# A change to a kernel

A Trainium2 kernel in Tile. Each change is traced through the code before it is run; then its result is given, and at the end why.

## The inputs

From the reference program:

~~~python
kernel_name = 'mk_decoder_postln_d1_seqx_r8_9e42a9'
~~~

The reference program's inputs, by name, type and shape:

~~~text
x: float32 [8, 128, 512]
ctx_4096: float32 [8, 128, 512]
L0_attn_scales_q: float32 [4, 4096]
L0_attn_scales_k: float32 [4, 1024]
L0_attn_scales_v: float32 [4, 1024]
L0_attn_scales_o: float32 [32, 512]
L0_attn_qw_q: int32 [512, 4096]
L0_attn_qw_k: int32 [512, 1024]
L0_attn_qw_v: int32 [512, 1024]
L0_attn_qw_o: int32 [4096, 512]
L0_xattn_Wq: float32 [512, 512]
L0_xattn_bq: float32 [512]
L0_xattn_Wk: float32 [512, 512]
L0_xattn_bk: float32 [512]
L0_xattn_Wv: float32 [512, 512]
L0_xattn_bv: float32 [512]
L0_ffn_weight: float32 [512, 512]
L0_ffn_lora_A: float32 [8, 512, 16]
L0_ffn_lora_B: float32 [8, 16, 512]
L0_ffn_gw1: float32 [32, 512]
L0_ffn_gb1: float32 [32]
L0_ffn_ln_gamma: float32 [32]
L0_ffn_ln_beta: float32 [32]
L0_ffn_gw2: float32 [8, 32]
L0_ffn_gb2: float32 [8]
~~~

## The kernel

This version passes the check below. Parts that the changes do not touch are left out, as marked.

~~~python
import math
from contextlib import ExitStack
import concourse.bass as bass
import concourse.tile as tile
from concourse import mybir
from concourse.bass import ts
from concourse.masks import make_causal_mask, make_identity
from concourse._compat import with_exitstack
F32 = mybir.dt.float32
F32R = mybir.dt.float32r
BF16 = mybir.dt.bfloat16
I32 = mybir.dt.int32
AF = mybir.ActivationFunctionType
ALU = mybir.AluOpType
AX = mybir.AxisListType
PSUM = bass.MemoryType.PSUM
P = 128
B, S, D = 8, 128, 512
N = B * S
KT = D // P
NH, NKV, HD = 32, 8, 128
REP = NH // NKV
COLS = (REP + 2) * HD
ZERO = 8.0
XH, XD = 16, 32
NE, R, TOPK = 8, 16, 2
GH = 4 * NE
FW = D + NE * R + GH
CAPACITY = int(3.0 * N / NE)
ALPHA = 1.0 / R
EPS = 1e-5
NEG = -1e30
HALF = 4
HN = HALF * S
LOAD = 10
OTHERS = {mybir.EngineType.DVE, mybir.EngineType.Activation, mybir.EngineType.Pool}
ORDERED = OTHERS | {mybir.EngineType.PE}
LEAD = 2
PROBS_AT = (24, 28)
AHEAD = 12
O_AT = (11, 13, 23, 25)
W_AT = (16, 17, 18, 23)
X_AT = (14, 15, 16, 17)
RAMP = 11
XL_ON = 'gvgv'
VALUES_FIRST = 12
VALUES_AT = (3, 3, 3, 3, 3, 3, 2)
SCORE_BANKS = ('sc', 'tr', 'av', 'po', 'proj', 'proj')
EARLY_AT = 8
POPS = 2
LATE_GROUPS = (4, 4)
SUM_ORDER = (0, 1, 2)
DIRECT = (6,)
FACTORS_AT = (1, 2)
WEIGH0_ON = 'vvgg'
WEIGH1_ON = 'vvgg'
LADD_AT = 4
GSUM_ON = 'g'
AV_SEQ = 'LENAXJfBWWfKffPWWGHhh'
GATES = ((0, 4, 'tr'), (4, 2, 'sc'), (6, 1, 'po'), (7, 1, 'tr'))
GATE_IN = 5
LATE_SOFT = 6
EVACUATE = (5, 6, 7)
EVACUATE_ON = 'a'
LAST = (0, 1, 3, 4, 5, 2, 6, 7)
AGAIN = ((0, 'av'), (1, 'po'))
END_SEQ = 'ffffffXfffkeNElffPwwfffgofGhTTffOTTffcfhCrrttussWFtFftUtFFDFDFDFDFDDDD'
TURNS = (1, 1, 2, 2, 2)
LOW_ON = 'vggg'
SOFT_ON = 'v'
EARLY_TURNS = ((0, 0, 3, 'av'), (0, 3, 3, 'po'), (1, 0, 3, 'av'), (1, 3, 3, 'po'))
APPLY_ON = 'ppppppav'
WEIGH_ON = 'vvgg'
FIRST_WEIGHED = (2, 0, 3, 1)
SEQUENCE = 'TppApOVpOpOp'
WINDOW = (8, 7, 6, 3)
D_PL = 2
D_CL = 3
D_EXP = 3
D_NORM = 6
D_COS = 4
D_SIN = 10
D_Q = 10
D_ACC = 0
D_STAT = 3
D_POW = 3
D_APPLY = 8
D_W = 6
D_OH = 3
D_OL = 6
D_VT = 6
S_PL = 3
S_CL = 5
S_EXP = 3
S_NORM = 7
S_COS = 3
S_SIN = 10
S_Q = 10
S_ACC = 0
S_W = 6
S_OH = 3
S_OL = 8
S_VT = 6
S_LOAD = 11
STARTING = 1
DELAYS = {
# ... lines 107 to 120 left out
FC = 'vvvvvvvvvv'
FQ = 'vgggvggggv'
FS = 'gvvvvvvvvv'
FO = 'gggg'
# ... lines 125 to 127 left out
FIRST_ON = {"cos": FC, "q": FQ, "sin": FS, "ol": FO}
THEN_ON = {"cos": "v", "q": "g", "sin": "g", "ol": "g"}
BANKS = {"proj": 4, "sc": 1, "tr": 1, "av": 1, "po": 1}
def f32(ap):
    return ap.bitcast(F32)
@with_exitstack
def decoder_kernel(ctx: ExitStack, tc: tile.TileContext, a: dict, out: bass.AP):
    nc = tc.nc
    const = ctx.enter_context(tc.tile_pool(name="const", bufs=1))
    stat = ctx.enter_context(tc.tile_pool(name="stat", bufs=4))
    banks = ctx.enter_context(tc.tile_pool(name="banks", bufs=1, space=PSUM))
    def bank(tag, name, shape=(P, 512)):
        return banks.tile(
            list(shape), F32, tag=tag, name=name, bufs=BANKS[tag]
        )
    def pool(name, side="left", bufs=1):
        cm = tc.tile_pool(name=name, bufs=bufs, side=side)
        return cm, cm.__enter__()
    def close(cm):
        cm.__exit__(None, None, None)
    ident = const.tile([P, P], F32, name="ident")
    make_identity(nc, ident)
    acc = const.tile([P, B, D], F32, name="acc")
    first = stat.tile([P, 1], F32, tag="first", name="first", bufs=1)
    causal = const.tile([P, P], BF16, name="causal")
    tables = const.tile([P, 4, S], F32, name="tables")
    cos_t = {m: tables[:, i, :] for i, m in enumerate("kq")}
    sin_t = {m: tables[:, 2 + i, :] for i, m in enumerate("kq")}
    scales = const.tile([P, NKV, REP + 2, KT], F32, name="scales")
    minus_half = const.tile([P, 1], F32, name="minus_half")
# ... lines 158 to 161 left out
    nc.scalar.activation(first[:], minus_half[:], AF.Exp)
    def split(hi, lo, src, lo_engine=None):
        nc.scalar.copy(hi, src)
        (lo_engine or nc.vector).tensor_tensor(lo, src, f32(hi), ALU.subtract)
    def split2(hi, lo, src, n=1):
        nc.scalar.copy(hi, src)
        later(n, lambda: nc.vector.tensor_tensor(lo, src, f32(hi), ALU.subtract))
    def statistics(x, name, wait=0, aggregations=None):
        st = stat.tile([P, 6], F32, tag="bn", name=f"bn_{name}")
        nc.vector.bn_stats(st[:], x)
        mv = stat.tile([P, 2], F32, tag="mv", name=f"mv_{name}")
# ... lines 173 to 176 left out
        rstd = stat.tile([P, 1], F32, tag="rstd", name=f"rstd_{name}")
        def power():
            nc.gpsimd.tensor_scalar(rstd[:], mv[:, 1:2], EPS, None, ALU.add)
            nc.gpsimd.tensor_tensor(rstd[:], rstd[:], minus_half[:], ALU.pow)
# ... lines 181 to 185 left out
    def normalised(x, name):
        st = stat.tile([P, 6], F32, tag="bn", name=f"bn_{name}")
        nc.vector.bn_stats(st[:], x)
        mv = stat.tile([P, 2], F32, tag="mv", name=f"mv_{name}")
        nc.vector.bn_aggr(mv[:], st[:])
        rstd = stat.tile([P, 1], F32, tag="rstd", name=f"rstd_{name}")
        nc.vector.tensor_scalar(rstd[:], mv[:, 1:2], EPS, None, ALU.add)
        nc.gpsimd.tensor_tensor(rstd[:], rstd[:], minus_half[:], ALU.pow)
        nmr = stat.tile([P, 1], F32, tag="nmr", name=f"nmr_{name}")
        nc.gpsimd.tensor_scalar(nmr[:], mv[:, 0:1], rstd[:], -1.0, ALU.mult, ALU.mult)
        return lambda: nc.scalar.activation(x, x, AF.Identity, scale=rstd[:], bias=nmr[:])
    def layernorm(dst, t, tag, wait=0):
        mv, rstd = statistics(acc[:, t, :], f"{tag}{t}", wait)
        return lambda: nc.vector.tensor_scalar(dst, acc[:, t, :], mv[:, 0:1], rstd[:], ALU.subtract, ALU.mult)
    delayed, slot, starting, instance = [], [0], [True], {}
    def later(n, f, projects=False):
        if slot[0] == 0 or n == 0:
            return f()
        delayed.append((slot[0] + n, f, projects))
    def delay(name):
        return DELAYS[name][0 if starting[0] else 1]
    def engine(name):
        n = instance[name] = instance.get(name, -1) + 1
        first = FIRST_ON[name]
        return nc.vector if (first[n] if n < len(first) else THEN_ON[name]) == "v" else nc.gpsimd
    def tick():
        slot[0] += 1
        due = sorted((d for d in delayed if d[0] <= slot[0]), key=lambda d: d[0])
        delayed[:] = [d for d in delayed if d[0] > slot[0]]
        for d in due:
            d[1]()
    def flush(of=(False, True)):
        while any(d[2] in of for d in delayed):
            d = min((d for d in delayed if d[2] in of), key=lambda d: d[0])
            delayed.remove(d)
            d[1]()
# ... lines 222 to 224 left out
    xh = xp.tile([P, KT, N], F32R, name="xh")
    xl = xp.tile([P, KT, N], F32R, name="xl")
    def load_qkv(g, w, kt):
        raw = proj.tile([P, COLS], I32, tag="raw", name=f"raw{g}_{kt}", bufs=3)
        nc.sync.dma_start(raw[:], a["qkv"][g, kt])
        for i in range(2):
            c = ts(i, COLS // 2)
            later(delay("load") + delay("w") * i, lambda c=c: nc.scalar.activation(w[:, kt, c], raw[:, c], AF.Copy, bias=-ZERO), True)
    def load_o(g, woh, wol, i):
        raw = proj.tile([P, D], I32, tag="oraw", name=f"oraw{g}_{i}", bufs=2)
        sc = proj.tile([P, D], F32, tag="osc", name=f"osc{g}_{i}", bufs=2)
        nc.sync.dma_start(raw[:], a["qw_o"][ts(g * REP + i, P), :])
        nc.sync.dma_start(sc[:], a["scales_o"][g * REP + i, :].partition_broadcast(P))
        w = proj.tile([P, D], F32, tag="ow", name=f"ow{g}_{i}", bufs=2)
        hi, lo = woh[:, i, :], wol[:, i, :]
        later(delay("load"), lambda: nc.vector.scalar_tensor_tensor(w[:], raw[:], ZERO, sc[:], ALU.subtract, ALU.mult), True)
        later(delay("load") + delay("oh"), lambda: nc.scalar.copy(hi, w[:]), True)
        later(delay("load") + delay("ol"), lambda: engine("ol").tensor_tensor(lo, w[:], f32(hi), ALU.subtract), True)
    def projection(g, hf, w, j, dst, then=None):
        n = f"{g}_{hf}_{j}"
        parts = []
        def whole(kt):
            if kt == 0:
                parts.append(bank("proj", f"ps{n}"))
            for i, (y, x) in enumerate(((w[:, kt, ts(j, HD)], xh), (w0_low(j)[:, kt, :], xh), (w[:, kt, ts(j, HD)], xl))):
                nc.tensor.matmul(
                    parts[0][:], y, x[:, kt, ts(hf, HN)], start=(kt == 0 and i == 0), stop=(kt == KT - 1 and i == 2)
                )
            if kt == KT - 1:
                nc.scalar.copy(dst, parts[0][:])
                if then:
                    then()
        if g == 0:
            return [lambda kt=kt: whole(kt) for kt in range(KT)]
        def group(kt):
# ... lines 260 to 265 left out
            if kt == 0:
                p = proj.tile([P, HN], F32, tag="part", name=f"part{n}", bufs=4)
# ... lines 268 to 275 left out
    def table(x):
        return x.unsqueeze(1).to_broadcast([P, HALF, S])
    def seqs(x):
        return x.rearrange("p (b s) -> p b s", b=HALF)
    def roped(g, hf, w, j, dst, m):
        n = f"{g}_{hf}_{j}"
        h = HD // 2
        x = proj.tile([P, HN], F32, tag="x", name=f"x{n}", bufs=3)
        def rope():
            sw = proj.tile([P, HN], F32, tag="sw", name=f"sw{n}", bufs=3)
            nc.sync.dma_start(sw[0:h], x[h:P])
            nc.sync.dma_start(sw[h:P], x[0:h])
            t = proj.tile([P, HN], F32, tag="t", name=f"t{n}", bufs=2)
            later(delay("cos"), lambda: engine("cos").tensor_tensor(seqs(t[:]), seqs(x[:]), table(cos_t[m]), ALU.mult), True)
            later(delay("sin"), lambda: engine("sin").tensor_tensor(seqs(sw[:]), seqs(sw[:]), table(sin_t[m]), ALU.mult), True)
            later(delay("q"), lambda: engine("q").tensor_tensor(dst, t[:], sw[:], ALU.add), True)
        return projection(g, hf, w, j, x[:], rope)
    def values(g, hf, w, vh, vl):
        n = f"{g}_{hf}"
        x = proj.tile([P, HN], F32, tag="x", name=f"xv{n}", bufs=3)
        def turn():
            tr = bank("tr", f"trv{n}", (P, HALF, HD))
            for t in range(HALF):
                nc.tensor.transpose(tr[:, t, :], x[:, ts(t, S)], ident[:])
            split2(vh[:], vl[:], tr[:])
        return projection(g, hf, w, REP + 1, x[:], lambda: later(delay("vt"), turn, True))
    def projections(g, hf, w, wo):
        n = f"{g}_{hf}"
        q = att.tile([P, REP, HN], F32, tag="q", name=f"q{n}", bufs=2)
        k = att.tile([P, HN], F32, tag="k", name=f"k{n}", bufs=2)
        vh = att.tile([P, HALF, HD], F32R, tag="vh", name=f"vh{n}", bufs=2)
        vl = att.tile([P, HALF, HD], F32R, tag="vl", name=f"vl{n}", bufs=2)
        units = roped(g, hf, w, REP, k[:], "k")
        for r in (REP - 1, *range(REP - 1)):
            units += roped(g, hf, w, r, q[:, r, :], "q")
        units += values(g, hf, w, vh, vl)
        return {"q": q, "k": k, "vh": vh, "vl": vl, "wo": wo}, units
    def attention_probs(g, b, t):
        j, n = b % HALF, f"{g}_{b}"
        sc = bank("sc", f"sc{n}", (P, REP, S))
        for r in range(REP):
            nc.tensor.matmul(sc[:, r, :], t["q"][:, r, ts(j, S)], t["k"][:, ts(j, S)], start=True, stop=True)
        nmx = stat.tile([P, REP], F32, tag="nmx", name=f"nmx{n}")
        p = att.tile([P, REP, S], F32, tag="p", name=f"p{n}", bufs=LEAD + 1)
# ... lines 320 to 324 left out
        den = stat.tile([P, REP], F32, tag="den", name=f"den{n}")
        rden = stat.tile([P, REP], F32, tag="rden", name=f"rden{n}")
        def exponentials():
            for r in range(REP):
                nc.scalar.activation(
                    p[:, r, :], p[:, r, :], AF.Exp, scale=-1.0, bias=nmx[:, r : r + 1],
                    accum_out=den[:, r : r + 1],
                )
        def normalise():
            nc.vector.reciprocal(rden[:], den[:])
            nc.gpsimd.tensor_tensor(p[:], p[:], rden[:].unsqueeze(2).to_broadcast([P, REP, S]), ALU.mult)
# ... lines 336 to 338 left out
    def attention_turn(g, b, p):
        n = f"{g}_{b}"
        tr = bank("tr", f"tr{n}", (P, REP, S))
        for r in range(REP):
            nc.tensor.transpose(tr[:, r, :], p[:, r, :], ident[:])
        ph = att.tile([P, REP, S], F32R, tag="ph", name=f"ph{n}", bufs=2)
        pl = att.tile([P, REP, S], F32R, tag="pl", name=f"pl{n}", bufs=2)
        split2(ph[:], pl[:], tr[:], delay("pl"))
        return ph, pl
    def attention_values(g, b, t, ph, pl):
        j, n = b % HALF, f"{g}_{b}"
        av = bank("av", f"av{n}", (P, REP, S))
        terms = ((t["vh"], ph), (t["vl"], ph), (t["vh"], pl))
        for i, (v, pt) in enumerate(terms):
            nc.tensor.matmul(av[:], v[:, j, :], pt[:], start=(i == 0), stop=(i == 2))
        ch = att.tile([P, REP, S], F32R, tag="ch", name=f"ch{n}", bufs=2)
        cl = att.tile([P, REP, S], F32R, tag="cl", name=f"cl{n}", bufs=2)
        split2(ch[:], cl[:], av[:], delay("cl"))
        return ch, cl
    def attention_out(g, b, t, ch, cl):
        woh, wol = t["wo"]
        po = []
# ... lines 361 to 371 left out
                    def normalise():
                        later(D_APPLY, layernorm(acc[:, b, :], b, "a", D_POW))
                    later(n, normalise)
        return [lambda i=i, c=c, w=w: part(i, c, w) for i, (c, w) in enumerate(((ch, woh), (ch, wol), (cl, woh)))]
    def new_qkv(g):
        return proj.tile([P, KT, COLS], F32R, tag="w", name=f"w{g}", bufs=2)
    def new_o(g):
        return tuple(att.tile([P, REP, D], F32R, tag=f"wo{m}", name=f"wo{m}{g}", bufs=2) for m in "hl")
    w, wo = new_qkv(0), new_o(0)
    wraw = proj.tile([P, KT, COLS], I32, tag="w", name="wraw", bufs=2)
    xraw = [
        att.tile([P, KT, HN], F32, tag=tag, name=f"xraw{hf}", bufs=2) for hf, tag in enumerate(("q", "woh"))
# ... lines 384 to 386 left out
    def load_x(hf, k):
        nc.sync.dma_start(xraw[hf][:, ts(k, 2), :], xview[:, ts(k, 2), ts(hf, HN)])
    def split_x(hf, kt):
        split(xh[:, kt, ts(hf, HN)], xl[:, kt, ts(hf, HN)], xraw[hf][:, kt, :], nc.gpsimd if (XL0_ON, XL_ON)[hf][kt] == "g" else None)
    w0_q = att.tile([P, REP, D], F32R, tag="wol", name="w0_q", bufs=2)
    w0_kv = proj.tile([P, KT, 2 * HD], F32R, name="w0_kv")
    def w0_low(j):
        return w0_q[:, :, ts(j, HD)] if j < REP else w0_kv[:, :, ts(j - REP, HD)]
    PIECES = [(slice(2 * i, 2 * i + 2), REP - 1, 2) for i in range(2)]
# ... lines 396 to 400 left out
    def load_w0(n):
        kts, j, m = PIECES[n]
        c = slice(j * HD, (j + m) * HD)
        nc.sync.dma_start(wraw[:, kts, c], wview[0][:, kts, c])
    def piece(x, n):
        return x.rearrange("p (k c) -> p k c", c=PIECES[n][2] * HD)
    def spread(n, tag):
        ps = bank(tag, f"spread{n}")[:, : sizes[n]]
        nc.tensor.matmul(ps, one_row, spread_w0[:1, starts[n] : starts[n + 1]], start=True, stop=True)
        return piece(ps, n)
    def load_spread(n0, n1):
        c = slice(starts[n0], starts[n1])
        nc.sync.dma_start(spread_w0[:, c], a["scales_first"][0, c].partition_broadcast(P))
    def scale_w0(n, scs):
        kts, j, m = PIECES[n]
        c = slice(j * HD, (j + m) * HD)
        x = piece(proj.tile([P, HN], F32, tag="part", name=f"scaled{n}", bufs=4)[:, : sizes[n]], n)
# ... lines 418 to 434 left out
    causal32 = proj.tile([P, P], F32, tag="x", name="causal32", bufs=3)
    make_causal_mask(nc, causal32, NEG)
    nc.vector.tensor_copy(causal[:], causal32[:])
    gw2 = const.tile([GH + 1, NE], F32, name="gw2")
    xb = {m: const.tile([P, KT], F32, name=f"xb{m}") for m in "kq"}
    rows = {"gb1": const.tile([P, GH], F32, name="row_gb1")}
    columns = {m: const.tile([GH, 1], F32, name=f"column_{m}") for m in ("gamma", "beta")}
    def load_small():
        nc.sync.dma_start(gw2[:], a["gw2T"])
        for m in "kq":
            nc.sync.dma_start(xb[m][:], a[f"b{m}T"])
        for m in columns:
            nc.sync.dma_start(columns[m][:], a[m])
        nc.sync.dma_start(rows["gb1"][:], a["gb1"].partition_broadcast(P))
    late, values_late = [], []
    xk = {"w": {}}
    def stage(m, tag):
        raw = xk["raw" + m] = att.tile([P, KT, D], F32, tag=tag, name=f"xwraw{m}", bufs=2)
        nc.sync.dma_start(raw[:], a[f"W{m}T"].rearrange("(k p) n -> p k n", p=P))
    def weights(m, work, n):
        w = xk["w"][m] = {p: work.tile([P, KT, D], F32R, tag=f"xw{m}{p}", name=f"xw{m}{p}") for p in "hl"}
        for kt in range(KT):
            c = w["h"][:, kt, :], w["l"][:, kt, :], xk["raw" + m][:, kt, :], nc.gpsimd
            later(n + 4 * kt, lambda c=c: split(*c))
    def open_keys():
        close(xp_cm)
        xk["wcm"], work = pool("xwk")
        weights("k", work, 2)
        raw = xk["ctx0"] = att.tile([P, KT, HN], F32, tag="q", name="ctxraw0", bufs=2)
        nc.sync.dma_start(raw[:], a["ctxT"].rearrange("(k p) n -> p k n", p=P)[:, :, ts(0, HN)])
    def open_cross():
        close(proj_cm)
        xk["kvcm"], kv = pool("xkv", "right")
        xk["kT"] = [kv.tile([P, KT, HN], F32, tag=f"kT{hf}", name=f"xkT{hf}") for hf in range(1)]
        raw = xk["ctx1"] = kv.tile([P, KT, HN], F32, tag="kT1", name="ctxraw1")
        nc.sync.dma_start(raw[:], a["ctxT"].rearrange("(k p) n -> p k n", p=P)[:, :, ts(1, HN)])
        bv_raw = att.tile([P, HN], F32, tag="k", name="bv_raw", bufs=2)[:2, :]
        nc.sync.dma_start(bv_raw, a["bv"].partition_broadcast(2))
        bias = kv.tile([2, D], F32R, name="bv_rows")
        both = kv.tile([2, P], F32R, name="both_rows")
        xk["cm"], work = pool("xwork", "right")
        c = xk["c"] = {
            m: [work.tile([P, HALF, KT, S], F32R, tag=f"c{m}{hf}", name=f"ctx{m}{hf}") for hf in range(2)] for m in "hl"
        }
        w = xk["w"]
        def bias_rows():
            nc.scalar.activation(both[:], ident[:2, :], AF.Copy, bias=1.0, scale=0.0)
            nc.scalar.copy(bias[:], bv_raw)
            nc.vector.tensor_tensor(bv_raw, bv_raw, f32(bias[:]), ALU.subtract)
            nc.vector.tensor_scalar(bias[:], f32(bias[:]), ident[:2, 0:1], None, ALU.mult)
            nc.vector.scalar_tensor_tensor(bias[:], bv_raw, ident[:2, 1:2], f32(bias[:]), ALU.mult, ALU.add)
        def context(hf, n):
            for kt in range(KT):
                x = (
                    c["h"][hf][:, :, kt, :],
                    c["l"][hf][:, :, kt, :],
                    seqs(xk[f"ctx{hf}"][:, kt, :]),
                    nc.gpsimd if kt % 2 else nc.vector,
                )
                later(n + 3 * kt, lambda x=x: split(*x))
        def keys(hf, o):
            half_c = {m: x[hf].rearrange("p b k s -> p k b s") for m, x in c.items()}
            def dst():
                if len(xk["kT"]) == hf:
                    xk["kT"].append(kv.tile([P, KT, HN], F32, tag=f"kT{hf}", name=f"xkT{hf}"))
                return xk["kT"][hf][:, o, :]
            return x_projection(dst, "k", w["k"], half_c, hf, o)
# ... lines 502 to 504 left out
            def part(kt):
                if kt == 0:
                    bk.append(bank("proj", f"pxv{t}"))
                for i, (x, y) in enumerate((("h", "h"), ("h", "l"), ("l", "h"))):
                    nc.tensor.matmul(
                        bk[0][:], c[x][hf][:, j, kt, :], w["v"][y][:, kt, :], start=(kt == 0 and i == 0), stop=False
                    )
                if kt == KT - 1:
                    nc.tensor.matmul(bk[0][:], both[:], bias[:], start=False, stop=True)
                    nc.scalar.copy(values_of(t), bk[0][:])
# ... lines 515 to 525 left out
    def values_of(t):
        hf, j = divmod(t, HALF)
        if len(xk["v"]) == hf:
            pl, tag = ((xk["kv"], "v"), (xk["work"], "ch0"))[hf]
            xk["v"].append(pl.tile([P, HALF, D], F32, tag=tag, name=f"xv{hf}"))
        return xk["v"][hf][:, j, :]
# ... lines 532 to 549 left out
    def half(h):
        g, hf = divmod(h, 2)
        if g not in o_w:
            o_w[g] = new_o(g)
        return projections(g, hf, qkv_w[g], o_w[g])
    ctx.enter_context(tc.manual_schedule(engines=ORDERED))
    slot[0] = 1
# ... lines 557 to 595 left out
    def at(s):
        g, b = divmod(s, B)
        return g, b, halves[s // HALF]
# ... lines 599 to 636 left out
        slots = SEQUENCE.count("p")
        done = 0
        for i, what in enumerate(SEQUENCE):
# ... lines 640 to 664 left out
    x1 = [
        {m: p.tile([P, KT, HN], F32R, tag=f"x1{m}", name=f"x1{m}{hf}") for m in "hl"}
        for hf, p in enumerate((e2, xq))
    ]
    qT = xq.tile([P, KT, N], F32, name="xqT")
    wq = {m: xq.tile([P, KT, D], F32R, name=f"xwq{m}") for m in "hl"}
    def load_wq(kt):
        raw = xr.tile([P, D], F32, tag="raw", name=f"xwraw{kt}", bufs=2)
        nc.sync.dma_start(raw[:], a["WqT"][ts(kt, P), :])
        return lambda: split(wq["h"][:, kt, :], wq["l"][:, kt, :], raw[:], nc.gpsimd)
    turn_n = [0]
    def other_bank(name, shape=(P, 512)):
        turn_n[0] += 1
        return bank(("sc", "tr", "av", "po")[turn_n[0] % 4], name, shape)
    def transposed(tr, t):
        for kt in range(KT):
            nc.tensor.transpose(tr[:, kt, :], acc[:, t, ts(kt, P)], ident[:])
        return tr
# ... lines 683 to 692 left out
        tr = transposed(other_bank(f"tr_x1{t}", (P, KT, S)), t)
# ... lines 694 to 698 left out
    def chunk(hf, m, rg):
        return (hf * KT + m) * 4 + rg
    def scores_of(c):
        k = c // 4
        if k not in quads:
            memory = {4: (e2, "x1h"), 5: (e2, "x1l"), 6: (xk["work"], "cl0"), 7: (xk["work"], "cl1")}
            if k in memory:
                pl, tag = memory[k]
                quads[k] = pl.tile([P, 4, HALF, S], F32, tag=tag, name=f"E{k}")
            else:
                quads[k] = ep.tile([P, 4, HALF, S], F32, tag=f"E{k}", name=f"E{k}")
        return quads[k][:, c % 4]
    xscale = 1.0 / math.sqrt(XD)
    LATE = len(LATE_GROUPS)
    EARLY = (2 * XH - sum(LATE_GROUPS)) // 4
    GROUPS = EARLY + LATE
    SIZES = (4,) * EARLY + LATE_GROUPS
    FIRST = [sum(SIZES[:i]) for i in range(GROUPS + 1)]
    gmax = ep.tile([P, EARLY, S], F32, name="gmax")
    gsum = ep.tile([P, EARLY, S], F32, name="gsum")
    lmax = ep.tile([P, 1 + LATE, S], F32, name="lmax")
    mx = ep.tile([P, S], F32, name="xmx")
    tops, lsum, sums, added, order, at_end = {}, [], {}, {}, list(SUM_ORDER), []
    def group_of(c):
        return next(i for i in range(GROUPS) if c < FIRST[i + 1])
    def max_of(gi):
        return gmax[:, gi, :] if gi < EARLY else lmax[:, gi - EARLY + 1, :]
    def late_sum(k, terms, n):
        sums.setdefault(k, (n, []))[1].extend(terms)
    def add_up():
        while order and order[0] in sums:
# ... lines 730 to 740 left out
    def across(x, n=HALF):
        return x.unsqueeze(1).to_broadcast([P, n, S])
    def by_token(x):
        return x.rearrange("p m s -> p s m")
# ... lines 745 to 759 left out
    def cross_scores(hf, m, rg):
        c = chunk(hf, m, rg)
        gi = group_of(c)
        i = c - FIRST[gi]
        if rg == 0:
            cross_products(hf, m)
        if i == 0:
            tops[gi] = xq.tile([P, HALF, S], F32, tag="top", name=f"top{gi}", bufs=1)
            nc.scalar.copy(tops[gi][:], burst[c][:])
        else:
            nc.vector.tensor_tensor(tops[gi][:], tops[gi][:], burst[c][:], ALU.max)
    def close_group(gi):
# ... lines 772 to 774 left out
        part = None if direct else ep.tile([P, HALF, S], F32, tag="part", name=f"part{gi}", bufs=1)
        e = [scores_of(c0 + i) for i in range(n)]
        def minus(i):
            nc.vector.tensor_tensor(e[i], burst.pop(c0 + i)[:], across(max_of(gi)), ALU.subtract)
        def exponential(i):
            nc.scalar.activation(e[i], e[i], AF.Exp, scale=xscale)
        def add(i):
            if direct:
                late_sum(gi - EARLY + 1, [e[i][:, j, :] for j in range(HALF)], n * HALF)
            elif i:
                (nc.gpsimd if early else nc.vector).tensor_tensor(
                    part[:], e[0] if i == 1 else part[:], e[i], ALU.add
                )
        def total():
            if early:
                nc.gpsimd.tensor_tensor(part[:, :2, :], part[:, :2, :], part[:, 2:, :], ALU.add)
                nc.gpsimd.tensor_tensor(gsum[:, gi, :], part[:, 0, :], part[:, 1, :], ALU.add)
            else:
                late_sum(gi - EARLY + 1, [part[:, j, :] for j in range(HALF)], HALF)
# ... lines 794 to 797 left out
        at = max(soft[1], soft[2])
        for i in range(n):
            if i >= 2:
                soon(at, lambda i=i: exponential(i))
            soon(at + (max(i, 1) if early else 1), lambda i=i: add(i))
        soon(at + (n - 1 if early else 1), total if not direct else lambda: None)
        if last:
            at_end.insert(
# ... lines 806 to 810 left out
            soon(
                at + LADD_AT,
                lambda: nc.vector.tensor_tensor(gmax[:], gmax[:], across(lmax[:, 0, :], EARLY), ALU.mult),
            )
        soft[2] = at
# ... lines 816 to 818 left out
    def early_factors():
        return [
            lambda: nc.vector.tensor_tensor(gmax[:], gmax[:], across(lmax[:, 0, :], EARLY), ALU.subtract),
            lambda: nc.scalar.activation(gmax[:], gmax[:], AF.Exp, scale=xscale),
            lambda: (nc.gpsimd if GSUM_ON == "g" else nc.vector).tensor_tensor(gsum[:], gsum[:], gmax[:], ALU.mult),
            lambda: late_sum(0, [gsum[:, i, :] for i in range(EARLY)], EARLY),
        ]
    soft = [{}, 0, 0]
    def soon(n, f):
        soft[0].setdefault(n, []).append(f)
    def soften():
        for f in soft[0].pop(soft[1], ()):
            f()
        soft[1] += 1
    def scored(hf, m, rg):
# ... lines 834 to 838 left out
        if c + 1 == FIRST[gi + 1]:
            if SIZES[gi] > 1:
                nc.vector.tensor_reduce(max_of(gi), by_token(tops[gi][:]), AX.X, ALU.max)
            if gi == GROUPS - 1:
                soft[2] = soft[1]
# ... lines 844 to 870 left out
    close(xq_cm)
    fw_cm, fwp = pool("fw", "right")
    fw = xk["work"].tile([P, KT, D], F32, tag="xwvh", name="fw")
    fg = fwp.tile([P, KT, FW - D], F32, name="fg")
    lb = fwp.tile([P, D], F32, name="lb")
# ... lines 876 to 879 left out
    for kt in range(KT):
        diagonal = fw[:, kt, ts(kt, P)]
        nc.gpsimd.tensor_tensor(diagonal, diagonal, ident[:], ALU.add)
    total = ep.tile([P, HALF, S], F32, tag="part", name="total", bufs=1)[:, : 1 + LATE, :]
    nc.vector.tensor_tensor(total, lsum[0][:], lmax[:], ALU.mult)
    nc.vector.tensor_reduce(mx[:], by_token(total), AX.X, ALU.add)
    nc.vector.reciprocal(mx[:], mx[:])
    def early_inverse(x, y):
        nc.vector.tensor_tensor(gmax[:, x:y, :], gmax[:, x:y, :], across(mx[:], y - x), ALU.mult)
    def weigh(b, m, engine):
        hf, j = divmod(b, HALF)
        c, end = chunk(hf, m, 0), chunk(hf, m, 0) + 4
        while c < end:
            gi = group_of(c)
            n = min(end, FIRST[gi + 1]) - c
            e = quads[c // 4][:, c % 4 : c % 4 + n, j, :]
            engine.tensor_tensor(e, e, across(max_of(gi), n), ALU.mult)
            c += n
    def turn_x2(t):
        tr = transposed(bank("tr", f"tr_x2{t}", (P, KT, S)), t)
        x2f[t] = fp.tile([P, KT, S], F32, tag="x2f", name=f"x2f{t}", bufs=3)
        nc.scalar.copy(x2f[t][:], tr[:])
    def gate_in(t):
        ps = bank("av", f"pg{t}", (P, FW - D))
        for kt in range(KT):
            nc.tensor.matmul(ps[:], x2f[t][:, kt, :], fg[:, kt, :], start=(kt == 0), stop=(kt == KT - 1))
        nc.scalar.copy(tmp[:, t, :], ps[:, :P])
        ht = h[:, t, :]
        nc.vector.tensor_tensor(ht, ps[:, P:], rows["gb1"][:], ALU.add)
        return normalised(ht, f"g{t}")
    outp = {}
    def main_product(t, tag):
        def part(kt):
            if t not in outp:
                outp[t] = bank(tag, f"pf{t}")
            nc.tensor.matmul(
                outp[t][:], x2f[t][:, kt, :], fw[:, kt, :], start=(kt == 0), stop=False, skip_group_check=True
            )
        return [lambda kt=kt: part(kt) for kt in range(KT)]
    def gate_turn(t, n, tag):
        tr = bank(tag, f"trh{t}", (P, 4, S))
        for j in range(n):
            nc.tensor.transpose(tr[:GH, j, :], h[:, t + j, :], ident[:])
        nc.scalar.activation(
            hT[:GH, t : t + n, :], tr[:GH, :n, :], AF.Relu, scale=columns["gamma"][:], bias=columns["beta"][:]
        )
    def gate_out(t, n, tag):
        pg = bank(tag, f"pgate{t}", (P, n, NE))
        for j in range(n):
            nc.tensor.matmul(pg[:, j, :], hT[:, t + j, :], gw2[:], start=True, stop=True)
        return pg
    def gate_top(t, n, pg):
        first = fp.tile([P, n], F32, name=f"gfirst{t}")
        second = fp.tile([P, n, NE], F32, name=f"second{t}")
        def each(x):
            return x.unsqueeze(2).to_broadcast([P, n, NE])
        def choose(k):
            gates = second[:] if k else pg[:]
            oh, largest = onehot[:, k, t : t + n, :], top[:, k, t : t + n]
            nc.vector.tensor_reduce(largest, gates, AX.X, ALU.max)
            if n == 1:
                nc.vector.scalar_tensor_tensor(oh[:, 0], gates[:, 0], largest, rank[:], ALU.is_equal, ALU.mult)
            else:
                nc.vector.tensor_tensor(oh, gates, each(largest), ALU.is_equal)
                nc.vector.tensor_tensor(oh, oh, rank[:].unsqueeze(1).to_broadcast([P, n, NE]), ALU.mult)
            nc.vector.tensor_reduce(first[:], oh, AX.X, ALU.max)
            nc.vector.tensor_tensor(oh, oh, each(first[:]), ALU.is_equal)
            if k == 0:
                nc.vector.scalar_tensor_tensor(second[:], oh, -3e38, gates, ALU.mult, ALU.add)
        def place():
            gates, before = rank_tiles[0][:, 0], rank_tiles[1]
            nc.vector.tensor_copy(gates, pg[:, 0, :])
            of, other = (gates.unsqueeze(i).to_broadcast([P, NE, NE]) for i in (2, 1))
            nc.vector.tensor_tensor(before[:, :, 0, :], other, of, ALU.is_gt)
            nc.vector.tensor_tensor(before[:, :, 1, :], other, of, ALU.is_ge)
            nc.vector.tensor_tensor(before[:], before[:], rank_tiles[2][:], ALU.mult)
            nc.vector.tensor_reduce(first[:], before[:].rearrange("p e a f -> p e (a f)"), AX.X, ALU.add)
            nc.vector.tensor_tensor(
                onehot[:, :, t, :], first[:].unsqueeze(1).to_broadcast([P, TOPK, NE]), rank_tiles[3][:], ALU.is_equal
            )
        def values():
            both = second[:]
            (nc.gpsimd if SOFT_ON == "g" else nc.vector).tensor_tensor(
                both, onehot[:, :, t, :], rank_tiles[0][:, 0].unsqueeze(1).to_broadcast([P, TOPK, NE]), ALU.mult
            )
            nc.vector.tensor_reduce(top[:, :, t], both, AX.X, ALU.add)
        if n == 1:
            first = fp.tile([P, NE], F32, name=f"place{t}")
            second = fp.tile([P, TOPK, NE], F32, name=f"both{t}")
            rank_tiles = [fp.tile([P, 1, NE], F32, name=f"gates{t}"), fp.tile([P, NE, 2, NE], F32, name=f"before{t}"), *orders]
            return [place, values]
        return [lambda: choose(0), lambda: choose(1)]
    def gate_softmax(t, n):
        p0, p1 = (pr[:, k, t : t + n] for k in range(TOPK))
        engine = nc.gpsimd if t and SOFT_ON == "g" else nc.vector
        def start():
            engine.tensor_tensor(p0, top[:, 1, t : t + n], top[:, 0, t : t + n], ALU.subtract)
            nc.scalar.activation(p1, p0, AF.Exp)
        def end():
            if t == 0:
                nc.vector.tensor_reduce(
                    earlier[:], onehot[:, :, :n, :].rearrange("p k t e -> p k e t"), AX.X, ALU.add
                )
            engine.tensor_scalar(p0, p1, 1.0, None, ALU.add)
            if engine is nc.vector:
                nc.vector.reciprocal(p0, p0)
            else:
                nc.gpsimd.tensor_tensor(p0, p0, minus_one[:].to_broadcast([P, n]), ALU.pow)
            engine.tensor_tensor(p1, p1, p0, ALU.mult)
            for k in range(TOPK):
                engine.tensor_tensor(
                    chosen[:, k, t : t + n, :],
                    onehot[:, k, t : t + n, :],
                    pr[:, k, t : t + n].unsqueeze(2).to_broadcast([P, n, NE]),
                    ALU.mult,
                )
        return [start, end]
    def engine_of(m, on=WEIGH_ON):
        return nc.vector if on[m] == "v" else nc.gpsimd
# ... lines 999 to 1001 left out
    early_inverse(KT, EARLY)
    nc.vector.tensor_tensor(lmax[:, 1:, :], lmax[:, 1:, :], across(mx[:], LATE), ALU.mult)
    for m in range(KT):
        weigh(1, m, engine_of(m, WEIGH1_ON))
    def open_ffn():
        nonlocal fp, tmp, h, hT, onehot, chosen, top, pr, rank, ones, orders, experts, earlier, minus_one
        cm, fp = pool("f")
        shared = xk["work"].tile([P, 2, B, S], F32, tag="ch1", name="tmp_hT")
        tmp = shared[:, 0]
        h = fp.tile([P, B, GH], F32, name="h")
        hT = shared[: GH + 1, 1]
        onehot = fp.tile([P, TOPK, B, NE], F32, name="onehot")
        chosen = fp.tile([P, TOPK, B, NE], F32, name="chosen")
        top = fp.tile([P, TOPK, B], F32, name="top")
        pr = fp.tile([P, TOPK, B], F32, name="pr")
        rank = fp.tile([P, NE], F32, name="rank")
        ones = fp.tile([P, P], F32, name="ones")
        orders = [
            fp.tile([P, NE, 2, NE], F32, name="order"),
            fp.tile([P, TOPK, NE], F32, name="places"),
        ]
        earlier = fp.tile([P, TOPK, NE], F32, name="earlier")
        minus_one = fp.tile([P, 1], F32, name="minus_one")
        experts = fp.tile([P, TOPK, NE], F32, name="experts")
        return cm
    fp = tmp = h = hT = onehot = chosen = top = pr = rank = ones = orders = experts = earlier = minus_one = f_cm = None
    x2f, apply, norm, fill, avs, pg = {}, {}, {}, [], {}, {}
    def cross_values(i):
        av = bank("sc", f"xav{i}", (P, KT, S))
        hf, j = divmod(i, HALF)
        for k in range(XH):
            m, g = divmod(k, 4)
            nc.tensor.matmul(
                av[ts(g, XD), m, :],
                values_of(i)[:, ts(k, XD)],
                scores_of(chunk(hf, m, g))[:, j, :],
                start=True,
                stop=True,
                tile_position=(0, g * XD),
            )
        avs[i] = fwp.tile([P, KT, S], F32, tag="raw", name=f"avs{i}", bufs=KT)
        nc.scalar.copy(avs[i][:], av[:])
    def cross_residual(i):
        tr = bank("po", f"tr_av{i}", (P, KT, S))
        for m in range(KT):
            nc.tensor.transpose(tr[:, m, :], avs[i][:, m, :], ident[:])
        res = acc[:, i, :].rearrange("p (d h) -> p d h", h=XH)
        nc.vector.tensor_tensor(
            res, res, tr[:].rearrange("p m (g d) -> p d m g", g=4).rearrange("p d m g -> p d (m g)"), ALU.add
        )
        apply[i] = normalised(acc[:, i, :], f"x{i}")
    def evacuate(t):
        if EVACUATE_ON == "a":
            nc.scalar.copy(acc[:, t, :], outp.pop(t)[:])
        else:
            nc.vector.tensor_copy(acc[:, t, :], outp.pop(t)[:])
    def gate(k, what):
        t, n, tag = GATES[k]
        if what == "G":
            gate_turn(t, n, tag)
        elif what == "H":
            pg[k] = gate_top(t, n, gate_out(t, n, tag))
        else:
            pg[k].pop(0)()
    def step(what, i, state):
        if what == "L" and i - 1 in apply:
            apply.pop(i - 1)()
        elif what == "W" and i + 2 < B:
            m = state["w"] = state.get("w", -1) + 1
            weigh(i + 2, m, engine_of(m))
        elif what == "A" and i < B:
            cross_values(i)
        elif what == "B" and i < B:
            cross_residual(i)
        elif what == "X" and i:
            turn_x2(i - 1)
        elif what == "P" and i:
            norm[i - 1] = gate_in(i - 1)
        elif what == "N" and norm:
            norm.pop(min(norm))()
        elif what in "GHh" and i == GATE_IN:
            gate(0, what)
        elif what in "JK" and i == B - 1:
            gate(1, "GH"["JK".index(what)])
        elif what == "E" and i in EVACUATE:
            evacuate(EVACUATE.index(i))
        elif what == "f" and fill:
            fill.pop(0)()
    for i in range(B):
        if i == 0:
            f_cm = open_ffn()
        if i == GATE_IN - 1:
            for e in range(NE):
                nc.gpsimd.memset(rank[:, e : e + 1], float(NE - e))
            nc.gpsimd.memset(ones[:], 1.0)
            nc.gpsimd.memset(minus_one[:], -1.0)
            for k in range(TOPK):
                nc.gpsimd.memset(orders[1][:, k, :], float(k))
            nc.vector.tensor_reduce(
                experts[:, 0], ident[:].rearrange("p (e r) -> p e r", r=R), AX.X, ALU.add
            )
            nc.gpsimd.tensor_scalar(experts[:, 1], experts[:, 0], ALPHA, None, ALU.mult)
            nc.gpsimd.tensor_copy(experts[:, 0], experts[:, 1])
            of, other = (rank[:].unsqueeze(i).to_broadcast([P, NE, NE]) for i in (2, 1))
            nc.vector.tensor_tensor(orders[0][:, :, 0, :], other, of, ALU.is_lt)
            nc.vector.tensor_tensor(orders[0][:, :, 1, :], other, of, ALU.is_gt)
            nc.gpsimd.memset(hT[GH : GH + 1], 1.0)
        state = {}
        for what in AV_SEQ:
            step(what, i, state)
        while fill:
# ... lines 1113 to 1115 left out
    lows = ep.tile([P, TOPK, B, S], F32, tag="E0", name="low")
    pair = ep.tile([P, TOPK, B, S], F32, tag="E1", name="pair")
    chosen_low, allowed_low = (pair[:, i] for i in range(2))
    allowed = fp.tile([P, TOPK], F32, name="allowed")
    counts = []
    def count():
        if not counts:
            gate(3, "h")
            counts.append(bank("tr", "pcount", (P, TOPK, NE)))
            nc.tensor.matmul(counts[0][:], ones[:], earlier[:], start=True, stop=False)
            for t in range(LATE_SOFT, B - 1):
                nc.tensor.matmul(counts[0][:], ones[:], onehot[:, :, t, :], start=False, stop=False)
            return
        pc, t = counts[0], B - 1
        nc.tensor.matmul(pc[:], ones[:], onehot[:, :, t, :], start=False, stop=True)
        own = fp.tile([P, TOPK, NE], F32, name="own")
        nc.vector.scalar_tensor_tensor(own[:], pc[:], float(CAPACITY), experts[:], ALU.is_le, ALU.mult)
        nc.vector.tensor_reduce(allowed[:], own[:], AX.X, ALU.add)
    def low_rank(k, t, n):
        x = tmp[:, t : t + n, :].rearrange("p t (e r) -> p t e r", r=R)
        y = (chosen_low, tmp)[k][:, t : t + n, :].rearrange("p t (e r) -> p t e r", r=R)
        (nc.gpsimd if LOW_ON[2 * (t > 0) + k] == "g" else nc.vector).tensor_tensor(
            y, x, chosen[:, k, t : t + n, :].unsqueeze(3).to_broadcast([P, n, NE, R]), ALU.mult
        )
    def turn_early(k, n, size, tag):
        tr = bank(tag, f"trt{k}_{n}", (P, 4, S))
        x = (chosen_low, tmp)[k]
        for i in range(size):
            nc.tensor.transpose(tr[:, i, :], x[:, LAST[n + i], :], ident[:])
        nc.scalar.copy(lows[:, k, n : n + size, :], tr[:, :size, :])
    late_turn, chosen_k = [], [0, 1]
    def turn_late(tag):
        n = B - LATE_SOFT
        tr = bank(tag, "trt_late", (P, TOPK, n, S))
        for i in range(n):
            for k in range(TOPK):
                nc.tensor.transpose(tr[:, k, i, :], (chosen_low, tmp)[k][:, LAST[LATE_SOFT + i], :], ident[:])
        late_turn.append(tr)
    def combine(n, size):
        if n < LATE_SOFT:
            x, y = (lows[:, k, n : n + size, :] for k in range(TOPK))
        else:
            x, y = (late_turn[0][:, k, n - LATE_SOFT : n - LATE_SOFT + size, :] for k in range(TOPK))
        to = lows[:, 0, n : n + size, :]
        nc.scalar.activation(to, x, AF.Identity, scale=allowed[:, 0:1])
        nc.vector.scalar_tensor_tensor(allowed_low[:, n : n + size, :], y, allowed[:, 1:2], to, ALU.mult, ALU.add)
    def again(t, tag):
        outp[t] = bank(tag, f"pa{t}")
        nc.tensor.matmul(outp[t][:], ident[:], acc[:, t, :], start=True, stop=False, skip_group_check=True)
    def finish(n):
        t = LAST[n]
# ... lines 1167 to 1170 left out
        if not whole:
            y = acc[:, t, :]
            nc.vector.tensor_tensor(y, y, ps[:], ALU.add)
        mine = []
        mv, rstd = statistics(y, f"f{t}", aggregations=mine)
        while aggregations:
            aggregations.pop(0)()
        if n % 3 == 0:
            o = fp.tile([P, D], F32, tag="x2f", name=f"o{t}", bufs=3)
        else:
            o = fwp.tile([P, D], F32, tag="raw", name=f"o{t}", bufs=KT)
        nmr = stat.tile([P, 1], F32, tag="nmr", name=f"nmr{t}")
        if APPLY_ON[n] == "p":
            mine.append(lambda: nc.gpsimd.tensor_scalar(nmr[:], mv[:, 0:1], rstd[:], -1.0, ALU.mult, ALU.mult))
        aggregations.extend(mine)
        def apply():
            if APPLY_ON[n] == "v":
                nc.vector.tensor_scalar(o[:], y, mv[:, 0:1], rstd[:], ALU.subtract, ALU.mult)
            else:
                if APPLY_ON[n] == "a":
                    nc.vector.tensor_scalar(nmr[:], mv[:, 0:1], rstd[:], -1.0, ALU.mult, ALU.mult)
                nc.scalar.activation(o[:], y, AF.Identity, scale=rstd[:], bias=nmr[:])
            nc.sync.dma_start(out[t], o[:])
# ... lines 1194 to 1198 left out
    ends, before, aggregations = list(range(B)), [], []
    for what in END_SEQ:
# ... lines 1201 to 1220 left out
        elif what in "go":
# ... lines 1222 to 1224 left out
        elif what in "eE":
# ... lines 1226 to 1228 left out
        elif what in "cC":
# ... lines 1230 to 1246 left out
        elif what in "FQ":
# ... lines 1248 to 1264 left out
def kernel(**inputs):
# ... lines 1266 to 1269 left out
    def flatT(x):
        return x.reshape(-1, x.shape[-1]).T
# ... lines 1272 to 1278 left out
    def by_head(x, heads):
        x = x.reshape(-1, P, NKV, heads * HD)
        return x.transpose(2, 0, 1, 3)
    def scales_by_head(x, heads):
        return x.reshape(KT, NKV, heads, HD).transpose(3, 1, 2, 0)
    def first_scales():
        q, k, v = (i[f"L0_attn_scales_{m}"][:, : n * HD] for m, n in (("q", REP), ("k", 1), ("v", 1)))
        early = np.concatenate([q[:, (REP - 1) * HD :], k], axis=1)
        return np.concatenate([x.reshape(-1) for x in (early, q[:, : (REP - 1) * HD], v)])[None]
# ... lines 1288 to 1323 left out
    for name, x in laid_out.items():
        x = np.ascontiguousarray(x)
        arrays[f"in_{name}"] = x
        args[name] = nc.dram_tensor(f"in_{name}", x.shape, mybir.dt.from_np(x.dtype), kind="ExternalInput").ap()
    out = nc.dram_tensor("out", (B, S, D), F32, kind="ExternalOutput").ap()
# ... lines 1329 to 1333 left out
~~~

## The check

Each version is built for the chip and then run in the instruction-level simulator with its race detector on. The run must end, and the outputs must be finite and agree with the reference within bounds. A version can fail by a data race, a semaphore race, a deadlock, NaN or inf, wrong values, a read of memory that it has not written, or a refusal by the build. The simulator fills memory that was never written with NaN and refuses most reads of bytes that still belong to an earlier tile. Tile gives a tile its slot at its first write; tiles of one tag take their slots in the order in which the code first writes them, while other ready work may be reordered; a deadlock over slots is found when the kernel is built. The race detector takes semaphore waits and drains, with what follows from them, as order. Queue order serves between TensorE's matmuls and transposes, except in the row-tile case below; on another engine it does not order a compute instruction's write after an earlier compute instruction's read, whatever the distance. It also counts as data races, when nothing orders them, two engines on one PSUM bank and 32-partition quadrant, reads included; two matmuls from different row tiles of one tiling mode into one bank and quadrant; and two Pool instructions in which different Q7 cores both read or both write the same 16 partitions, the cores being counted from each operand's start partition. A wait on an engine's compute instruction covers its earlier compute instructions. Most reads of SBUF or PSUM bytes last written under another tensor's name are refused, padding included.

## Change 1, to the kernel above

~~~diff
--- before.py
+++ after.py
@@ -56,8 +56,8 @@
 WEIGH1_ON = 'vvgg'
 LADD_AT = 4
 GSUM_ON = 'g'
-AV_SEQ = 'LENAXJfBWWfKffPWWGHhh'
-GATES = ((0, 4, 'tr'), (4, 2, 'sc'), (6, 1, 'po'), (7, 1, 'tr'))
+AV_SEQ = 'LAHXfNEJBWWhhGffKfPWW'
+GATES = ((0, 4, 'av'), (4, 2, 'sc'), (6, 1, 'po'), (7, 1, 'tr'))
 GATE_IN = 5
 LATE_SOFT = 6
 EVACUATE = (5, 6, 7)
@@ -880,6 +880,46 @@
     for kt in range(KT):
         diagonal = fw[:, kt, ts(kt, P)]
         nc.gpsimd.tensor_tensor(diagonal, diagonal, ident[:], ALU.add)
+    fp = tmp = h = hT = onehot = chosen = top = pr = rank = ones = orders = experts = earlier = minus_one = f_cm = None
+    def open_ffn():
+        nonlocal fp, tmp, h, hT, onehot, chosen, top, pr, rank, ones, orders, experts, earlier, minus_one
+        cm, fp = pool("f")
+        shared = xk["work"].tile([P, 2, B, S], F32, tag="ch1", name="tmp_hT")
+        tmp = shared[:, 0]
+        h = fp.tile([P, B, GH], F32, name="h")
+        hT = shared[: GH + 1, 1]
+        onehot = fp.tile([P, TOPK, B, NE], F32, name="onehot")
+        chosen = fp.tile([P, TOPK, B, NE], F32, name="chosen")
+        top = fp.tile([P, TOPK, B], F32, name="top")
+        pr = fp.tile([P, TOPK, B], F32, name="pr")
+        rank = fp.tile([P, NE], F32, name="rank")
+        ones = fp.tile([P, P], F32, name="ones")
+        orders = [
+            fp.tile([P, NE, 2, NE], F32, name="order"),
+            fp.tile([P, TOPK, NE], F32, name="places"),
+        ]
+        earlier = fp.tile([P, TOPK, NE], F32, name="earlier")
+        minus_one = fp.tile([P, 1], F32, name="minus_one")
+        experts = fp.tile([P, TOPK, NE], F32, name="experts")
+        return cm
+    def gate_constants():
+        for e in range(NE):
+            nc.gpsimd.memset(rank[:, e : e + 1], float(NE - e))
+        nc.gpsimd.memset(ones[:], 1.0)
+        nc.gpsimd.memset(minus_one[:], -1.0)
+        for k in range(TOPK):
+            nc.gpsimd.memset(orders[1][:, k, :], float(k))
+        nc.vector.tensor_reduce(
+            experts[:, 0], ident[:].rearrange("p (e r) -> p e r", r=R), AX.X, ALU.add
+        )
+        nc.gpsimd.tensor_scalar(experts[:, 1], experts[:, 0], ALPHA, None, ALU.mult)
+        nc.gpsimd.tensor_copy(experts[:, 0], experts[:, 1])
+        of, other = (rank[:].unsqueeze(i).to_broadcast([P, NE, NE]) for i in (2, 1))
+        nc.vector.tensor_tensor(orders[0][:, :, 0, :], other, of, ALU.is_lt)
+        nc.vector.tensor_tensor(orders[0][:, :, 1, :], other, of, ALU.is_gt)
+        nc.gpsimd.memset(hT[GH : GH + 1], 1.0)
+    f_cm = open_ffn()
+    gate_constants()
     total = ep.tile([P, HALF, S], F32, tag="part", name="total", bufs=1)[:, : 1 + LATE, :]
     nc.vector.tensor_tensor(total, lsum[0][:], lmax[:], ALU.mult)
     nc.vector.tensor_reduce(mx[:], by_token(total), AX.X, ALU.add)
@@ -1003,28 +1043,6 @@
     nc.vector.tensor_tensor(lmax[:, 1:, :], lmax[:, 1:, :], across(mx[:], LATE), ALU.mult)
     for m in range(KT):
         weigh(1, m, engine_of(m, WEIGH1_ON))
-    def open_ffn():
-        nonlocal fp, tmp, h, hT, onehot, chosen, top, pr, rank, ones, orders, experts, earlier, minus_one
-        cm, fp = pool("f")
-        shared = xk["work"].tile([P, 2, B, S], F32, tag="ch1", name="tmp_hT")
-        tmp = shared[:, 0]
-        h = fp.tile([P, B, GH], F32, name="h")
-        hT = shared[: GH + 1, 1]
-        onehot = fp.tile([P, TOPK, B, NE], F32, name="onehot")
-        chosen = fp.tile([P, TOPK, B, NE], F32, name="chosen")
-        top = fp.tile([P, TOPK, B], F32, name="top")
-        pr = fp.tile([P, TOPK, B], F32, name="pr")
-        rank = fp.tile([P, NE], F32, name="rank")
-        ones = fp.tile([P, P], F32, name="ones")
-        orders = [
-            fp.tile([P, NE, 2, NE], F32, name="order"),
-            fp.tile([P, TOPK, NE], F32, name="places"),
-        ]
-        earlier = fp.tile([P, TOPK, NE], F32, name="earlier")
-        minus_one = fp.tile([P, 1], F32, name="minus_one")
-        experts = fp.tile([P, TOPK, NE], F32, name="experts")
-        return cm
-    fp = tmp = h = hT = onehot = chosen = top = pr = rank = ones = orders = experts = earlier = minus_one = f_cm = None
     x2f, apply, norm, fill, avs, pg = {}, {}, {}, [], {}, {}
     def cross_values(i):
         av = bank("sc", f"xav{i}", (P, KT, S))
@@ -1079,7 +1097,7 @@
             norm[i - 1] = gate_in(i - 1)
         elif what == "N" and norm:
             norm.pop(min(norm))()
-        elif what in "GHh" and i == GATE_IN:
+        elif (what == "G" and i == GATE_IN) or (what in "Hh" and i == GATE_IN + 1):
             gate(0, what)
         elif what in "JK" and i == B - 1:
             gate(1, "GH"["JK".index(what)])
@@ -1088,24 +1106,6 @@
         elif what == "f" and fill:
             fill.pop(0)()
     for i in range(B):
-        if i == 0:
-            f_cm = open_ffn()
-        if i == GATE_IN - 1:
-            for e in range(NE):
-                nc.gpsimd.memset(rank[:, e : e + 1], float(NE - e))
-            nc.gpsimd.memset(ones[:], 1.0)
-            nc.gpsimd.memset(minus_one[:], -1.0)
-            for k in range(TOPK):
-                nc.gpsimd.memset(orders[1][:, k, :], float(k))
-            nc.vector.tensor_reduce(
-                experts[:, 0], ident[:].rearrange("p (e r) -> p e r", r=R), AX.X, ALU.add
-            )
-            nc.gpsimd.tensor_scalar(experts[:, 1], experts[:, 0], ALPHA, None, ALU.mult)
-            nc.gpsimd.tensor_copy(experts[:, 0], experts[:, 1])
-            of, other = (rank[:].unsqueeze(i).to_broadcast([P, NE, NE]) for i in (2, 1))
-            nc.vector.tensor_tensor(orders[0][:, :, 0, :], other, of, ALU.is_lt)
-            nc.vector.tensor_tensor(orders[0][:, :, 1, :], other, of, ALU.is_gt)
-            nc.gpsimd.memset(hT[GH : GH + 1], 1.0)
         state = {}
         for what in AV_SEQ:
             step(what, i, state)
~~~

### Trace

1. Hunks in the diff's order.
   - `AV_SEQ` is reordered to `LAHXfNEJBWWhhGffKfPWW`. `GATES[0]` moves from PSUM tag `tr` to `av`.
   - `open_ffn` (pool `f`, tile `tmp_hT` on tag `ch1`) and the `fp = tmp = ... = None` line move above `total`. The constants become `gate_constants()`, and both are called there.
   - The old definitions are removed.
   - In `step`, gate 0's `G` stays at i = 5, while `H` and `h` go to i = 6.
   - The calls in the loop at i = 0 and i = 4 are removed.

2. Letter counts. The old string has four `f`, four `W`, two `h`, and one each of L, E, N, A, X, J, B, K, P, G, H. The new one has f, ff, f = 4; WW, WW = 4; hh = 2; the rest once each. No action is dropped, and `state["w"]` still runs 0..3.

3. Python names. Does `nonlocal` find its bindings? The `None` line stands in `decoder_kernel` before `open_ffn`, and the second `None` line is gone, so nothing wipes the tiles after `f_cm = open_ffn()`. `gate_constants` only reads `rank`, `ones`, `orders`, `experts`, `hT` and `minus_one`. Its `i` belongs to the generator, and `of`, `other`, `e`, `k` are local. Names resolve.

4. Does `h[:, 0:4]` hold normalised data when `G` reads it? `P` at i sets `norm[i-1]`; `N` at i+1 pops it. At i = 1, `N` finds nothing and `P` sets 0. At i = 2, `N` pops 0. At i = 5, `N` pops 3, and `G` comes after `N` in the new string. `gate_turn(0, 4, 'av')` therefore reads h 0..3 after their in-place activations. `P` at i = 5 then writes h[4], which `G` does not read.

5. Gate 1. At i = 7, `J` transposes h[4] and h[5]. `N` popped 4 at i = 6 and pops 5 at i = 7, ahead of `J`. Bank `sc` held `xav7` from `A`, evacuated by `nc.scalar.copy(avs[i][:], av[:])` before `J` in the order. `K` follows and takes `sc` for its gates once the Relu has read the transpose. No cycle forms.

6. Bank `av`, one buffer. i = 4 `P`: pg3, released by the scalar copy and the vector add. i = 5 `G`: trh0, released by the Relu activation. i = 5 `P`: pg4. i = 6 `H`: pgate0, whose readers are all in `choose(0)`; `choose(1)` takes `second`. i = 6 `P`: pg5 needs pgate0 released. Could the ordered queues deadlock here? Between `H` and `P` stand X (`tr`), f (unseen tag), B (`po`), and `hh`, so `choose(0)` is issued on Vector before pg5's matmuls in code order and depends on nothing after them. It closes, and each bank change is a tile release that Tile orders, so the accesses of two tiles do not overlap on `av`.

7. Are `pg[0]` and its pops consistent? At i = 5 `H` and `h` match neither gate branch, nor E or f. At i = 6 `H` creates the list of two and `hh` empties it. At i = 7 the condition is false. onehot and top 0..3 are complete before `END_SEQ`, where `gate_softmax` is a consumer. `hT` rows 0..31 for t = 0..3 come from i = 5, and row 32 from the memset.

8. Evacuation now follows the first `f`. Does a `proj` bank run out? The lines that extend `fill` are partly left out. `x2f[i-1]` exists only from `X` at i, and the queue is drained at the iteration's end, so a plausible refill there puts product t at iteration t+2: pf0..pf3 at i = 2..5, exactly four banks. pf4 starts at i = 6, after `E` at i = 5 freed pf0; pf5 at i = 7 after pf1 at i = 6; pf6 in `END_SEQ` after pf2 at i = 7. Under that reading the order of `f` and `E` inside one iteration does not matter. `evacuate` overwrites `acc[t]` long after `turn_x2(t)` read it.

9. Other orders inside an iteration. `L` precedes `X`, so `turn_x2(i-1)` reads the normalised acc. `A` reads scores weighed two iterations earlier and copies `sc` out. `x2f` has three buffers: `X` at i reuses that of t = i-4, last read by its main product at about i-2. `rstd` and `nmr` have four buffers, with at most two live sets (x_i, g_{i-1}), both used before `B` at i+1 creates the next.

10. Slot `ch1`. Its first writer was `nc.scalar.copy(tmp[:, t, :], ...)`; now it is the Pool memset of `hT[GH : GH + 1]`. Are earlier readers finished? The earlier visible tenant is `ctxh1`, read by key and value matmuls. `E7` already takes `cl1` before this point, so the matmuls reading `cl1` are ahead in the order; the term order ("h","h"), ("h","l"), ("l","h") puts the ch1 and cl1 reads of each value together. No wait points forward.
    The Pool also read `ch1` in `split` (the subtraction from `f32(hi)`). Pool queue order would not suffice, since Q7 cores are not mutually ordered, as the Trainium skill's GPSIMD reference says. The memset starts at partition 32, so its core differs. However, the matmuls waited for that subtraction's `cl1` output, and the slot release waits for the matmuls, which orders it.

11. Partial overlap in `tmp_hT`: the memset covers partition 32 of the second half, the Relu partitions 0..31, and `tmp` the first half. Bytes are disjoint, and the transposed-gate reads of 33 partitions find all of them written under `tmp_hT`.

12. Pool `f` opens earlier with the same tiles. Does an allocation then collide? `total` uses the existing tag `part` of `ep`. `fwp` is on the right, and was opened before in both versions. No printed line between the old and new places closes a pool; three lines after `engine_of` are left out. Growth is nil. First writes to `rank`, `ones` and the rest are still the same Pool and Vector instructions with the same operands, only earlier. `experts` reads `ident`, long written, and `orders[0]` reads `rank` after its eight memsets through Tile's dependency.

13. Weighing. The riskiest new access is pgate0 in `av` held from `H` to `hh`, closed by `hh` standing before `P`. Next is the Pool memset into `ch1`, closed by the release through the value matmuls. The rest is timing. The remaining doubt lies in the unseen refill of `fill` and the unseen lines between the two pool positions. The forecast is a pass.

Verdict before the run: it passes the check (chance of passing: 85 in 100).

### Result

The version passed the check. It also gave the right result on a Trainium2 chip.

## Why change 1 passed

A near version deadlocked:

~~~text
DeadlockException: Deadlock detected!
Tile pg5_7652 (needed by I-7653, InstMatmult from kernel.py::945) is waiting for a slot of tag 'av' of pool 'banks' (bufs=1); all of that tag's slots are held by pgate0_7616.
If the tiles on a line above must be live at the same time, raise bufs= for their tag or give some of them another tag.
  line 1329, in kernel: with tile.TileContext(nc) as tc:
~~~

From that version to this one:

~~~diff
--- before.py
+++ after.py
@@ -57,5 +57,5 @@
 LADD_AT = 4
 GSUM_ON = 'g'
-AV_SEQ = 'LAHXfNEJBWWGffKfPWWhh'
+AV_SEQ = 'LAHXfNEJBWWhhGffKfPWW'
 GATES = ((0, 4, 'av'), (4, 2, 'sc'), (6, 1, 'po'), (7, 1, 'tr'))
 GATE_IN = 5
~~~

`banks` gives tag `av` one buffer, and the change moves gate 0 onto it through `GATES`. At i = 6, `H` makes `pgate0` there, and `P` needs the same slot for `pg5`. In the passing string `hh` stands between them. The first `h` runs `choose(0)`, which holds every read of `pg`: the `tensor_reduce`, the `is_equal` and the `scalar_tensor_tensor` into `second`. `choose(1)` reads only `second`. So the slot's release depends on nothing issued after the matmuls of `pg5`.

The near version differs only in `AV_SEQ`: `hh` stood at the end, after `P`. Under `manual_schedule(engines=ORDERED)` the Vector instructions keep the written order. The reads of `pgate0` then came behind the `ht` add, which reads `pg5`. That tile could not be written until `pgate0` was released, which is a cycle. The message names this pair: `pg5_7652` waits for tag `av`, held by `pgate0_7616`. The message gives the holder and the waiter; the Vector half of the cycle comes from the code.

The rule is that with a one-buffer tag no reader of its tile may depend on the next tile's first write, or, on an engine that `manual_schedule` keeps in written order, stand in that order behind that write or whatever waits on it. It comes from the code and the message. The changed line in `step` puts `H` and `h` in the same iteration, i = 6.

The trace in hindsight. The forecast was right, for the real cause. Step 6 decided it: it placed `choose(0)` ahead of the matmuls of `pg5`, and step 13 named that access as the riskiest.

Step 9 is false in one place: "`A` reads scores weighed two iterations earlier". `W` weighs i + 2, so this holds from i = 2 on; for i = 1 the scores were weighed before the loop by `weigh(1, m, engine_of(m, WEIGH1_ON))`.

Step 8 rested on a guess at the left-out refill of `fill`, and step 12 on left-out lines after `engine_of`. The result shows no deadlock or refusal from either, but does not confirm the guessed refill. It also shows that the earlier Pool memset into `ch1` raised no race in the check.

To carry over. When a reordering string or a tag table puts a second tile on a one-buffer PSUM tag, list that tag's tiles in issue order for each iteration, and check that every reader of one is issued before anything on the readers' engine that makes the next one's first write or waits for it.
